# A change to a kernel

A Trainium2 kernel in Tile. Each change is traced through the code before it is run; then its result is given, and at the end why.

## The inputs

From the reference program:

~~~python
kernel_name = 'mk_xattn_ffn_d1_seqx_r4_08d96b'
~~~

The reference program's inputs, by name, type and shape:

~~~text
x: float32 [16, 256, 256]
ctx_1024: float32 [16, 256, 256]
L0_xattn_w_q: float32 [256, 256]
L0_xattn_w_k: float32 [256, 256]
L0_xattn_w_v: float32 [256, 256]
L0_xattn_w_o: float32 [256, 256]
L0_ffn_q_node_w: float32 [15, 256]
L0_ffn_q_node_b: float32 [15]
L0_ffn_q_w1: float32 [16, 256, 64]
L0_ffn_q_b1: float32 [16, 64]
L0_ffn_q_w2: float32 [16, 64, 256]
L0_ffn_q_b2: float32 [16, 256]
L0_ffn_k_node_w: float32 [15, 256]
L0_ffn_k_node_b: float32 [15]
L0_ffn_k_w1: float32 [16, 256, 64]
L0_ffn_k_b1: float32 [16, 64]
L0_ffn_k_w2: float32 [16, 64, 256]
L0_ffn_k_b2: float32 [16, 256]
L0_ffn_v_node_w: float32 [15, 256]
L0_ffn_v_node_b: float32 [15]
L0_ffn_v_w1: float32 [16, 256, 64]
L0_ffn_v_b1: float32 [16, 64]
L0_ffn_v_w2: float32 [16, 64, 256]
L0_ffn_v_b2: float32 [16, 256]
~~~

## The kernel

This version passes the check below. Parts that the changes do not touch are left out, as marked.

~~~python
from contextlib import ExitStack
import concourse.bass as bass
import concourse.tile as tile
from concourse import mybir
from concourse.masks import make_identity
from concourse._compat import with_exitstack
FP = mybir.dt.float32
BF = mybir.dt.bfloat16
I32 = mybir.dt.int32
AF = mybir.ActivationFunctionType
ALU = mybir.AluOpType
AX = mybir.AxisListType
P = 128
NB, S, D = 16, 256, 256
T = NB * S
NH, DH = 16, 16
HR = 32
G = P // HR
HCH = NH // G
NF, NL, NN, HW = 3, 16, 15, 64
PB = 2
TP = PB * S
NP = NB // PB
NT = TP // P
DC = D // P
HC = NL * HW // P
NJ = T // P + NL - 1
EPS = 1e-5
MASKED = -1e30
@with_exitstack
def xattn_ffn(ctx: ExitStack, tc: tile.TileContext, x, ctxT, wq, wk, wv, wo,
              node_w, node_b, w1, b1, w2, b2, out):
    nc = tc.nc
    PS = bass.MemoryType.PSUM
    ET = mybir.EngineType
    const = ctx.enter_context(tc.tile_pool(name="const", bufs=1))
    xs = [nc.dram_tensor(f"xs_{f}", (NL * (P + T), D), FP, kind="Internal").ap() for f in range(NF)]
    ys = [nc.dram_tensor(f"ys_{f}", (NJ * P, D), FP, kind="Internal").ap() for f in range(NF)]
    xres = const.tile([P, T // P, D], FP, tag="xres", name="xres")
    ident = const.tile([P, P], FP, tag="ident", name="ident")
    make_identity(nc, ident)
    later = const.tile([P, S], FP, tag="later", name="later")
# ... lines 43 to 45 left out
    own, first = [], []
    for e in range(2):
        for dst, n, row in ((own, DH, DH * e), (first, 1, DH * (1 - e))):
            t = const.tile([P, 1], FP, tag=f"rows{e}{n}", name=f"rows{e}{n}")
            with tc.tile_pool(name="setup", bufs=1) as pool:
                w = pool.tile([P, G, n], FP, tag=f"w{e}{n}", name=f"w{e}{n}")
# ... lines 52 to 57 left out
    for e in range(2):
        t = const.tile([P, 1], FP, tag=f"scaled{e}", name=f"scaled{e}")
        nc.vector.tensor_scalar(t, own[e], DH ** -0.5, None, ALU.mult)
        scaled.append(t)
    above = const.tile([P, P], BF, tag="above", name="above")
# ... lines 63 to 65 left out
    every = const.tile([P, P], BF, tag="every", name="every")
    nc.gpsimd.memset(every, 1.0)
    region = const.tile([P, NF, NL], FP, tag="region", name="region")
    nc.gpsimd.iota(region, pattern=[[0, NF], [P + T, NL]], base=P, channel_multiplier=0,
                   allow_small_or_imprecise_dtypes=True)
    number = const.tile([P, 1], FP, tag="number", name="number")
    nc.gpsimd.iota(number, pattern=[[0, 1]], base=0, channel_multiplier=1,
                   allow_small_or_imprecise_dtypes=True)
    leaves = const.tile([P, T // P, NF, NL], BF, tag="leaves", name="leaves")
    dest = const.tile([P, T // P, NF], FP, tag="dest", name="dest")
    dest_i = const.tile([P, T // P, NF], I32, tag="dest_i", name="dest_i")
    ones = const.tile([P, NT * NF, 1], FP, tag="ones", name="ones")
    nc.gpsimd.memset(ones, 1.0)
    parts = const.tile([P, 2 * NT], FP, tag="parts", name="parts")
    nc.gpsimd.memset(parts, -1.0 / D)
    eps = const.tile([P, 2 * NT], FP, tag="eps", name="eps")
    nc.gpsimd.memset(eps, EPS)
    tot = const.tile([P, NF * NL], FP, tag="tot", name="tot")
    follows = const.tile([P, NF, NL], FP, tag="follows", name="follows")
    nc.gpsimd.memset(follows, 1.0)
    nc.gpsimd.memset(follows[:, :, 0:1], 0.0)
    nb_sb = const.tile([P, 1], FP, tag="nb", name="nb_sb")
    nc.gpsimd.memset(nb_sb, 0.0)
    for e in range(2):
        nc.gpsimd.dma_start(out=nb_sb[HW * e:HW * e + NF * NN, :], in_=node_b.rearrange("o n -> n o"))
    leafw = ctx.enter_context(tc.tile_pool(name="leafw", bufs=2))
    AFTER = {"reuse_waits": "tile"}
    b1_sb = const.tile([HW, NF, NL // 2, 2], FP, tag="b1", name="b1_sb")
    for e in range(2):
        nc.gpsimd.dma_start(out=b1_sb[:, :, :, e],
                            in_=b1[e * HW:(e + 1) * HW, :].rearrange("h (f c) -> h f c", f=NF))
    w1_sb, w2_sb = {}, {}
    def leaf_weights(f, pool, engine):
        w1_sb[f] = pool.tile([P, DC, NL * HW], FP, tag="w1", name=f"w1_{f}")
        engine.dma_start(out=w1_sb[f], in_=w1[f].rearrange("(c p) n -> p c n", p=P))
        w2_sb[f] = pool.tile([HW + 1, NL, D], FP, tag="w2", name=f"w2_{f}")
        engine.dma_start(out=w2_sb[f][0:HW], in_=w2[f].rearrange("(l h) n -> h l n", h=HW))
        engine.dma_start(out=w2_sb[f][HW:HW + 1], in_=b2[f:f + 1])
    nc.scalar.preload_act_table_set("natural_log_exp_and_others")
    late = ctx.enter_context(tc.tile_pool(name="late", bufs=2))
    def first_stage(stack):
        one = stack.enter_context(tc.tile_pool(name="one", bufs=1))
        two = stack.enter_context(tc.tile_pool(name="two", bufs=2))
        three = stack.enter_context(tc.tile_pool(name="three", bufs=3))
        six = stack.enter_context(tc.tile_pool(name="six", bufs=6))
        ps = stack.enter_context(tc.tile_pool(name="ps_c", bufs=1, space=PS))
        banks = [[ps.tile([P, TP], FP, tag=f"b{i}{g}", name=f"bank{i}{g}") for g in range(G)] for i in range(2)]
        xts, cts = {}, {}
        def load_x(p):
            xts[p] = xres[:, p * NT:(p + 1) * NT, :]
            nc.sync.dma_start(out=xts[p], in_=x[p * TP:(p + 1) * TP, :].rearrange("(t p) d -> p t d", p=P))
        def load_ctx(p):
            cts[p] = two.tile([P, DC, TP], FP, tag="ctx", name=f"ctx_{p}")
            nc.sync.dma_start(out=cts[p], in_=ctxT[:, p * TP:(p + 1) * TP].rearrange("(c p) t -> p c t", p=P))
        load_x(0)
        load_ctx(0)
        def weight(name, src):
            t = one.tile([P, DC, src.shape[1]], FP, tag=name, name=name)
            nc.sync.dma_start(out=t, in_=src.rearrange("(c p) n -> p c n", p=P))
            return t
        wk_sb, wq_sb, wv_sb, wo_sb = (weight(n, w) for n, w in (("wk", wk), ("wq", wq), ("wv", wv), ("wo", wo)))
        nw_sb = one.tile([P, DC, HW], FP, tag="nw", name="nw")
# ... lines 128 to 130 left out
        for i in range(2):
            va = one.tile([P, NT, NH, HR], FP, tag=f"va{i}", name=f"va{i}")
# ... lines 133 to 135 left out
            mx = one.tile([P, 2, G, HR], FP, tag=f"mx{i}", name=f"mx{i}")
            nc.gpsimd.memset(mx, 0.0)
            mxs.append(mx)
        spots, used = [banks[0] + banks[1]], [0]
        def bank():
            used[0] += 1
            return spots[0][(used[0] - 1) % len(spots[0])]
        qTs, kTs, aTs, xns, xnTs, gos, ways, sofar = {}, {}, {}, {}, {}, {}, {}, {}
        sums = one.tile([P, 2 * NT], FP, tag="sums", name="sums")
        negm = one.tile([P, 2 * NT], FP, tag="negm", name="negm")
        squares = one.tile([P, 2 * NT], FP, tag="squares", name="squares")
        def add_up(p, tiles):
            for t in tiles:
                junk = two.tile([P, D], BF, tag="junka", name=f"junks_{p}_{t}")
                nc.scalar.activation(junk, xts[p][:, t, :], AF.Identity, accum_out=sums[:, t:t + 1])
        def means(a, b):
            nc.vector.tensor_tensor(negm[:, a:b], sums[:, a:b], parts[:, a:b], ALU.mult)
        def spread(k, p, tiles):
            for t in tiles:
                junk = two.tile([P, D], BF, tag="junka", name=f"junkq_{k}_{p}_{t}")
                nc.scalar.activation(junk, xts[p][:, t, :], AF.Square, bias=negm[:, 4 * k + t:4 * k + t + 1],
                                     accum_out=squares[:, 4 * k + t:4 * k + t + 1])
        scales, logs = {}, {}
        def roots(a, b, name):
            n = b - a
            ve = three.tile([P, 2 * NT], FP, tag="ve", name=f"ve{name}")[:, 0:n]
            nc.vector.scalar_tensor_tensor(ve, squares[:, a:b], 1.0 / D, eps[:, a:b], ALU.mult, ALU.add)
            ln = three.tile([P, 2 * NT], FP, tag="ln", name=f"ln{name}")[:, 0:n]
            nc.scalar.activation(ln, ve, AF.Ln)
            y = three.tile([P, 2 * NT], FP, tag="y0", name=f"y0{name}")[:, 0:n]
            nc.scalar.activation(y, ln, AF.Exp, scale=-0.5)
            logs[0] = ve, y
        def rstd(a, b, name):
            ve, y = logs[0]
            t = three.tile([P, 2 * NT], FP, tag="yt", name=f"yt{name}")[:, 0:b - a]
            nc.vector.tensor_tensor(t, ve, y, ALU.mult)
            nc.vector.scalar_tensor_tensor(t, t, -0.5, y, ALU.mult, ALU.mult)
            rs = two.tile([P, 2 * NT], FP, tag="rs", name=f"rs{name}")
            nc.vector.scalar_tensor_tensor(rs[:, a:b], t, 1.5, y, ALU.add, ALU.mult)
            nm = two.tile([P, 2 * NT], FP, tag="nm", name=f"nm{name}")
            nc.vector.tensor_tensor(nm[:, a:b], negm[:, a:b], rs[:, a:b], ALU.mult)
            scales[0] = rs, nm
        def normalise(k, p, tiles):
            kind = "ab"[k]
            if tiles[0] == 0:
                pool = late if k else one
                xns[kind, p] = pool.tile([P, NT, D], FP, tag="xn" + kind, name=f"xn{kind}{p}")
            rs, nm = scales[0]
            for t in tiles:
                i = 4 * k + t
                nc.gpsimd.tensor_scalar(xns[kind, p][:, t, :], xts[p][:, t, :], rs[:, i:i + 1], nm[:, i:i + 1],
                                        ALU.mult, ALU.add)
        def turn(kind, p, h):
            if h == 0:
                xnTs[kind, p] = one.tile([P, DC, TP], FP, tag="xnT" + kind, name=f"xnT{kind}_{p}")
            pt = bank().rearrange("p (c t) -> p c t", c=DC)
            for c in range(DC):
                for t in range(2):
                    nc.tensor.transpose(pt[:, c, t * P:(t + 1) * P], xns[kind, p][:, 2 * h + t, c * P:(c + 1) * P], ident)
            nc.scalar.copy(xnTs[kind, p][:, :, h * S:(h + 1) * S], pt)
        def project(p, m, w, src, dst, scale, bias):
            pk = bank()
            for d in range(DC):
                nc.tensor.matmul(pk, w[:, d, m * P:(m + 1) * P], src[:, d, :], start=(d == 0), stop=(d == DC - 1))
            for e in range(2):
                nc.scalar.activation(dst[:, 2 * m + e, :], pk, AF.Identity, scale=scale[e], bias=bias[e])
        def queries(p, m):
            if m == 0:
                qTs[p] = two.tile([P, HCH, TP], FP, tag="xqT", name=f"xqT_{p}")
            project(p, m, wq_sb, xnTs["a", p], qTs[p], scaled, (0.0, 0.0))
        def keys(p, m):
            if m == 0:
                kTs[p] = two.tile([P, HCH, TP], FP, tag="xkT", name=f"xkT_{p}")
                aTs[p] = two.tile([P, DC, TP], FP, tag="aT", name=f"aT_{p}")
            project(p, m, wk_sb, cts[p], kTs[p], own, first)
        def values(p, h):
            pv = bank()
            for t in range(2):
                for d in range(DC):
                    at = (2 * h + t) * P
                    nc.tensor.matmul(pv[:, t * D:(t + 1) * D], cts[p][:, d, at:at + P], wv_sb[:, d, :],
                                     start=(d == 0), stop=(d == DC - 1))
            nc.scalar.copy(vas[p % 2][:, 2 * h:2 * h + 2, :, 0:DH], pv.rearrange("p (t h d) -> p t h d", t=2, d=DH))
        def residual(p, h):
            po = bank()
            for t in range(2):
                for d in range(DC):
                    at = (2 * h + t) * P
                    nc.tensor.matmul(po[:, t * D:(t + 1) * D], aTs[p][:, d, at:at + P], wo_sb[:, d, :],
                                     start=(d == 0), stop=(d == DC - 1))
            for t in range(2):
                xt = xts[p][:, 2 * h + t, :]
                nc.vector.tensor_tensor_reduce(xt, po[:, t * D:(t + 1) * D], xt, 1.0, 0.0, ALU.add, ALU.add,
                                               sums[:, NT + 2 * h + t:NT + 2 * h + t + 1])
        turned_nodes, backs = {}, {}
        def nodes(p, a=0, n=NT):
            w = n // 2 * P
            pn = bank()[:, 0:w]
            for d in range(DC):
                for e in range(2):
                    at = a * P + e * w
                    nc.tensor.matmul(pn[HW * e:HW * e + HW], nw_sb[:, d, :], xnTs["b", p][:, d, at:at + w],
                                     start=(d == 0), stop=(d == DC - 1), skip_group_check=True)
            tn = one.tile([P, D], FP, tag="tn", name=f"tn_{p}_{a}")
            nc.scalar.activation(tn[:, 0:w], pn, AF.Identity, bias=nb_sb)
            turned_nodes[p, a] = tn
        def back(p, a=0, n=NT):
            tn = turned_nodes.pop((p, a))
            pt = bank()[:, 0:n * HW].rearrange("p (j r) -> p j r", r=P)
            for j in range(n // 2):
                nc.tensor.transpose(pt[:, j, :], tn[:, j * P:(j + 1) * P], ident)
            gos[p, a] = two.tile([P, NT, NF * NN], FP, tag="go", name=f"go_{p}_{a}")[:, 0:n]
            for e in range(2):
                nc.vector.tensor_scalar(gos[p, a][:, e * n // 2:(e + 1) * n // 2], pt[:, :, HW * e:HW * e + NF * NN], 0.0, None, ALU.is_ge)
        def route(p, levels, a=0, n=NT):
            t0 = p * NT + a
            go = gos[p, a].rearrange("p t (f n) -> p (t f) n", f=NF)
            for k in levels:
                if k == 8:
                    nxt = leaves[:, t0:t0 + n].rearrange("p t f (k e) -> p (t f) k e", e=2)
                else:
                    nxt = two.tile([P, NT * NF, k, 2], FP, tag=f"w{2 * k}", name=f"way{2 * k}_{p}_{a}")[:, 0:n * NF]
                way = ways.pop((p, a)) if k > 1 else ones[:, 0:n * NF]
                nc.vector.tensor_tensor(nxt[:, :, :, 1], way, go[:, :, k - 1:2 * k - 1], ALU.mult)
                nc.vector.tensor_tensor(nxt[:, :, :, 0], way, nxt[:, :, :, 1], ALU.subtract)
                ways[p, a] = nxt.rearrange("p t n e -> p t (n e)")
        def add_leaves(p, a=0, n=NT):
            t0 = p * NT + a
            for t in range(t0, t0 + n + (t0 + n == T // P - 2)):
                sofar[t] = six.tile([P, NF * NL], BF, tag="sofar", name=f"sofar_{t}")
                if t == 0:
                    nc.gpsimd.memset(sofar[t], 0.0)
                else:
                    nc.gpsimd.tensor_tensor(sofar[t], sofar[t - 1],
                                            leaves[:, t - 1].rearrange("p f l -> p (f l)"), ALU.add)
        rows = []
        ranks = {}
        def tile_leaves(t):
            return leaves[:, t].rearrange("p f l -> p (f l)")
        def totals():
            t = T // P - 2
            bank_of_totals = bank()
            for i, b in enumerate((sofar[t], tile_leaves(t), tile_leaves(t + 1))):
                nc.tensor.matmul(bank_of_totals[:, 0:NF * NL], every, b, start=(i == 0), stop=(i == 2))
            nc.vector.tensor_copy(tot, bank_of_totals[:, 0:NF * NL])
        def counts(p, a=0, n=NT):
# ... lines 282 to 289 left out
            rk = two.tile([P, NT, NF * NL], FP, tag="rk", name=f"rk_{t0}")[:, 0:n]
# ... lines 291 to 295 left out
        def places(p, a=0, n=NT):
            t0 = p * NT + a
            nc.vector.tensor_reduce(dest[:, t0:t0 + n].rearrange("p t f -> p (t f)"), ranks.pop((p, a)), AX.X, ALU.add)
            nc.vector.tensor_tensor(dest_i[:, t0:t0 + n], dest[:, t0:t0 + n], dest[:, t0:t0 + n], ALU.max)
            rows.extend((f, t0 + t, xns["b", p][:, a + t, :]) for f in range(NF) for t in range(n))
            rows.sort(key=lambda r: r[0] if r[1] >= (NP - 2) * NT else -1)
        scatters, ending = {f: [] for f in range(NF)}, [False]
        zero = one.tile([P, D], FP, tag="tn", name="zero")
        nc.gpsimd.memset(zero, 0.0)
        def zeros():
            for f in range(NF):
                z = nc.gpsimd.dma_start(out=xs[f].rearrange("(l r) d -> r l d", l=NL)[0:P],
                                        in_=zero.unsqueeze(1).to_broadcast([P, NL, D]))
                tc.add_to_no_dep_group(f"xs_{f}", z.ins)
                scatters[f].append(z)
        def send(n):
            if ending[0]:
                n = min(n, sum(f == 0 or t < (NP - 2) * NT for f, t, _ in rows))
            for f, t, row in rows[:n]:
                s = nc.gpsimd.indirect_dma_start(
                    out=xs[f], out_offset=bass.IndirectOffsetOnAxis(ap=dest_i[:, t, f:f + 1], axis=0),
                    in_=row, in_offset=None)
                if scatters[f]:
                    tc.declare_no_dep(s.ins, group=f"xs_{f}", reason="each token has a row of its own")
                tc.add_to_no_dep_group(f"xs_{f}", s.ins)
                scatters[f].append(s)
            del rows[:n]
        at2, probabilities = {}, {}
        def maxima(bk, p, b, c):
# ... lines 325 to 331 left out
            for g in range(G):
                for qt in range(2):
                    n = (qt + 1) * P
                    junk = two.tile([P, S], BF, tag="junk", name=f"junk_{p}_{b}_{c}_{qt}_{g}")
                    nc.vector.tensor_tensor_reduce(junk[:, 0:n], bk[g][:, qt * P:qt * P + n], later[:, S - n:], -1.0,
                                                   -MASKED, ALU.add, ALU.min, mxs[c % 2][:, qt, g, h:h + 1])
        def turn_max(bk, p, b, c):
            pm = bk[2][:, 0:S]
            for qt in range(2):
                nc.tensor.transpose(pm[:, qt * P:(qt + 1) * P], mxs[c % 2][:, qt].rearrange("p h r -> p (h r)"), ident)
            q = qTs[p][:, c, b * S:(b + 1) * S]
            nc.vector.tensor_tensor(q, pm, q, ALU.add)
        def probs(bk, p, b, c):
            q, k = qTs[p][:, c, b * S:(b + 1) * S], kTs[p][:, c, b * S:(b + 1) * S]
            for kt in range(2):
                for g in range(G):
                    r = slice(HR * g, HR * g + HR)
                    nc.tensor.matmul(bk[g][:, 0:3 * P].rearrange("p (k n) -> p k n", n=P)[:, kt:3 - kt:2 - kt, :],
                                     k[r, kt * P:(kt + 1) * P], q[r, kt * P:], start=True, stop=True)
            pT = two.tile([P, G, 3, P], FP, tag="pT", name=f"pT_{p}_{b}_{c}")
            pf = pT.rearrange("p g k n -> p g (k n)")
            for g in range(G):
                nc.scalar.activation(pf[:, g, :], bk[g][:, 0:3 * P], AF.Exp)
            probabilities[p, b, c] = pT
        def causal(p, b, c):
            pf = probabilities[p, b, c].rearrange("p g k n -> p g (k n)")
            nc.gpsimd.affine_select(out=pf[:, :, 0:S], in_=pf[:, :, 0:S], compare_op=ALU.is_ge, fill=0.0, base=0,
                                    pattern=[[0, G], [0, 2], [1, P]], channel_multiplier=-1)
        def weighted(bk, p, b, c):
# ... lines 361 to 368 left out
            tv = two.tile([P, S // HR, HR], FP, tag="tv", name=f"tv_{p}_{b}_{c}")
            nc.vector.transpose(tv.rearrange("p n r -> p (n r)"), av)
            rd = three.tile([P, S // HR], FP, tag="rd", name=f"rd_{p}_{b}_{c}")
            nc.vector.reciprocal(rd, tv[:, :, DH])
            m, e = divmod(c, 2)
            if e == 0:
                at2[b, m] = two.tile([P, S // HR, 2, DH], FP, tag="at2", name=f"at2_{p}_{b}_{m}")
# ... lines 376 to 378 left out
        def turned_back(p, b, c):
            m, e = divmod(c, 2)
            if e == 1:
                nc.vector.transpose(aTs[p][:, m, b * S:(b + 1) * S], at2[b, m].rearrange("p n e d -> p (n e d)"))
        STEPS = PB * HCH
# ... lines 384 to 387 left out
            def put(i, where, f, *args):
                plan[i][where].append(lambda: f(*args))
            def norm(i, k, q, tiles, name):
                a, b = 4 * k + tiles[0], 4 * k + tiles[-1] + 1
                put(i, 2, means, a, b)
                put(i, 2, spread, k, q, tiles)
                put(i, 2, roots, a, b, name)
                put(i, 2, rstd, a, b, name)
                put(i, 2, normalise, k, q, tiles)
# ... lines 397 to 498 left out
        LATER = {2: lambda: leaf_weights(0, leafw, nc.gpsimd), 12: lambda: leaf_weights(1, leafw, nc.gpsimd), 6: zeros}
# ... lines 500 to 544 left out
        def finish():
            send(len(rows))
            ending[0] = False
            return scatters, lambda: send(1), [xns["b", p] for p in range(NP - 2, NP)]
        return finish
    def tables(pool, psum):
        shape = [P, NF, NL]
        flat = lambda t: t.rearrange("p f l -> p (f l)")
        cnt = pool.tile(shape, I32, tag="cnt", name="cnt")
        nc.vector.tensor_scalar(flat(cnt), tot, float(P - 1), None, ALU.add)
        nc.vector.tensor_scalar(cnt, cnt, 7, None, ALU.logical_shift_right)
        end = pool.tile(shape, FP, tag="end", name="end")
        nc.vector.tensor_tensor_scan(flat(end), flat(follows), flat(cnt), 0.0, ALU.mult, ALU.add)
        past = pool.tile([P, NF, NL + 1], FP, tag="past", name="past")
        nc.vector.memset(past[:, :, 0:1], 1.0)
        nc.vector.tensor_scalar(past[:, :, 1:], end, number, None, ALU.is_le)
        shift = pool.tile(shape, FP, tag="shift", name="shift")
        nc.vector.scalar_tensor_tensor(flat(shift), flat(end), float(P), tot, ALU.mult, ALU.subtract)
        nc.vector.tensor_tensor(shift, shift, region, ALU.subtract)
        begin = pool.tile(shape, FP, tag="begin", name="begin")
        nc.vector.scalar_tensor_tensor(begin, number.to_broadcast([P, NF * NL]).rearrange("p (f l) -> p f l", l=NL),
                                       float(P), shift, ALU.mult, ALU.subtract)
        mine = pool.tile(shape, FP, tag="mine", name="mine")
        nc.vector.tensor_tensor(mine, past[:, :, 0:NL], past[:, :, 1:], ALU.subtract)
        tab = pool.tile([P, 2, NF], FP, tag="tab", name="tab")
        nc.vector.tensor_reduce(tab[:, 0, :], past[:, :, 1:NL], AX.X, ALU.add)
        rows = []
        for f in range(NF):
            own = pool.tile([P, NL], FP, tag=f"own{f}", name=f"own{f}")
            nc.vector.tensor_tensor_reduce(own, begin[:, f, :], mine[:, f, :], 1.0, 0.0, ALU.mult, ALU.add,
                                           tab[:, 1, f:f + 1])
            pr = psum.tile([1, 2, P // 2], FP, tag="h", name=f"prow_{f}")
            for i in range(2):
                nc.tensor.matmul(pr[:, i, :], tab[:, i, f:f + 1], ident[:, 0:P // 2], start=True, stop=True)
            row = pool.tile([1, 2, P // 2], I32, tag=f"row{f}", name=f"row{f}")
            nc.vector.tensor_copy(row, pr)
            rows.append(row)
        return rows, shift
    def second_stage(stack, scatters, send_one, rest):
        one = stack.enter_context(tc.tile_pool(name="f_one", bufs=1, **AFTER))
        three = stack.enter_context(tc.tile_pool(name="f_three", bufs=3, **AFTER))
        six = stack.enter_context(tc.tile_pool(name="f_six", bufs=6, **AFTER))
        ten = stack.enter_context(tc.tile_pool(name="f_ten", bufs=10, **AFTER))
        ps = stack.enter_context(tc.tile_pool(name="ps_f", bufs=2, space=PS, **AFTER))
        leaf_weights(2, one, nc.sync)
        NBUF = 4
        ws1_all = one.tile([P, NBUF, DC, P], FP, tag="ws1", name="ws1")
        hT_all = one.tile([HW + 1, NBUF, P], FP, tag="hT", name="hT")
        nc.gpsimd.memset(ws1_all[:, :, :, HW:], 0.0)
        nc.gpsimd.memset(hT_all[HW:], 1.0)
        ws1 = [ws1_all[:, i] for i in range(NBUF)]
        hT = [hT_all[:, i] for i in range(NBUF)]
        row, shift = tables(one, ps)
        spot_i = const.tile([P, NF, T // P], I32, tag="spot_i", name="spot_i")
        spot_of.append(spot_i)
        def spots(f):
            own = one.tile([P, T // P, NL], FP, tag="own", name=f"own_{f}")
            nc.vector.tensor_tensor(own, leaves[:, :, f, :],
                                    shift[:, f, :].unsqueeze(1).to_broadcast([P, T // P, NL]), ALU.mult)
            spot = one.tile([P, T // P], FP, tag="spot", name=f"spot_{f}")
            nc.vector.tensor_reduce(spot, own, AX.X, ALU.add)
            nc.vector.tensor_tensor(spot_i[:, f, :], spot, dest[:, :, f], ALU.add)
        why = "worked out on chip from counts, and clamped"
        work = [(f, j) for f in range(NF) for j in range(NJ)]
        xTs, ys_ps = {}, {}
        def fetch(i):
            f, j = work[i]
            at = nc.values_load(row[f][0:1, 1, j:j + 1], engines=[ET.SP], min_val=0, max_val=NL * (P + T) - P,
                                skip_runtime_bounds_check_because=why)
            xt = ten.tile([P, D], FP, tag="xt", name=f"xt_{f}_{j}")
            ld = nc.sync.dma_start(out=xt, in_=xs[f][bass.ds(at, P), :])
            for s in scatters[f]:
                tc.add_manual_dep(ld.ins, s.ins.name, mybir.DependencyInfo(
                    mybir.DependencyClass.Sync, mybir.DependencyReason.DATA), reason="any token may be read")
            return xt
        leaf_of = {}
        tick = one.tile([1, 1], FP, tag="tick", name="tick")
        def leaf(i, engine):
            f, j = work[i]
            return nc.values_load(row[f][0:1, 0, j:j + 1], engines=[engine], min_val=0, max_val=NL - 1,
                                  skip_runtime_bounds_check_because=why)
        def staged(i):
            f, j = work[i]
            w = w1_sb[f].rearrange("p c (l h) -> p c l h", h=HW)
            nc.vector.tensor_copy(ws1[i % NBUF][:, :, 0:HW],
                                  w[:, :, bass.ds(leaf(i, ET.DVE), 1), :].rearrange("p c l h -> p c (l h)"))
            leaf_of[i] = leaf(i, ET.PE)
        def turn(i, xt):
            if i % 2 == 0:
                xTs[i // 2] = ps.tile([P, 2, DC, P], FP, tag="x", name=f"px_{i}")
            pt = xTs[i // 2]
            for c in range(DC):
                nc.tensor.transpose(pt[:, i % 2, c, :], xt[:, c * P:(c + 1) * P], ident)
            if i % 2 or i == len(work) - 1:
                n = i % 2 + 1
                xT = three.tile([P, 2, DC, P], FP, tag="xT", name=f"xT_{i}")
                nc.scalar.copy(xT[:, 0:n], pt[:, 0:n])
                xTs[i // 2] = xT
        def layer1(i):
            ph = ps.tile([P, P], FP, tag="h", name=f"ph_{i}")
            w = ws1[i % NBUF]
            for c in range(DC):
                nc.tensor.matmul(ph, w[:, c, :], xTs[i // 2][:, i % 2, c, :], start=(c == 0), stop=(c == DC - 1))
            f, j = work[i]
            nc.scalar.activation(hT[i % NBUF][0:HW], ph[0:HW], AF.Relu,
                                 bias=b1_sb[:, f].rearrange("h c e -> h (c e)")[:, bass.ds(leaf(i, ET.Activation), 1)])
        def layer2(i):
            f, j = work[i]
            if j % 2 == 0:
                ys_ps[f, j // 2] = ps.tile([P, 2, D], FP, tag="y", name=f"py_{f}_{j}")
            py = ys_ps[f, j // 2]
            nc.tensor.matmul(py[:, j % 2, :], hT[i % NBUF],
                             w2_sb[f][:, bass.ds(leaf_of.pop(i), 1), :].rearrange("h l d -> h (l d)"),
                             start=True, stop=True)
            if j % 2 or j == NJ - 1:
                n = j % 2 + 1
                y = six.tile([P, 2, D], FP, tag="y", name=f"y_{f}_{j}")
                nc.vector.tensor_copy(y[:, 0:n], py[:, 0:n])
                j0 = j - j % 2
                nc.sync.dma_start(out=ys[f][j0 * P:(j + 1) * P, :].rearrange("(t p) d -> p t d", p=P), in_=y[:, 0:n])
        AHEAD = 9
        fetched = {i: fetch(i) for i in range(AHEAD)}
        for i in range(len(work) + 4):
            if i + AHEAD < len(work):
                fetched[i + AHEAD] = fetch(i + AHEAD)
            if i in (NJ, NJ + 4, NJ + 8):
                spots((i - NJ) // 4)
            if i < len(work):
                staged(i)
                turn(i, fetched.pop(i))
            if 0 <= i - 2 < len(work):
                layer1(i - 2)
            if 0 <= i - 3 < len(work):
                layer2(i - 3)
            f, j = divmod(i, NJ)
            if f == 0 and i % 2 == 0 and 4 <= i < 40 or 0 < f < NF and j >= 7 and j % 5:
                nc.gpsimd.tensor_copy(tick, hT[(i - 2) % NBUF][0:1, 0:1])
                if f == 0:
                    send_one()
                else:
                    next(rest, None)
        assert next(rest, rest) is rest
    def gathers(pool, sent):
        for f in range(2):
            old = [w1_sb[f].rearrange("p c (t d) -> p (c t) d", d=D)] + (sent if f else [])
            old = [t[:, i] for t in old for i in range(t.shape[1])]
            room = 2 * NB - len(old)
            for t in range(2 * NB):
                got[f, t] = gather(pool.tile([P, D], FP, tag=f"g{f}", bufs=room, name=f"g_{f}_{t}") if t < room
                                   else old[t - room], f, t)
                yield
    def gather(g, f, t):
        nc.gpsimd.indirect_dma_start(
            out=g, out_offset=None, in_=ys[f],
            in_offset=bass.IndirectOffsetOnAxis(ap=spot_of[0][:, f, t:t + 1], axis=0))
        return g
    def third_stage(stack, pool):
        two = stack.enter_context(tc.tile_pool(name="a_two", bufs=2, **AFTER))
        three = stack.enter_context(tc.tile_pool(name="a_three", bufs=3, **AFTER))
        ps = stack.enter_context(tc.tile_pool(name="ps_a", bufs=2, space=PS, **AFTER))
        def v(t):
            if t < n:
                got[2, t] = gather(pool.tile([P, D], FP, tag="g2", bufs=6, name=f"g_2_{t}"), 2, t)
        def turn(b, f):
            pt = ps.tile([P, DC, S], FP, tag="t", name=f"pt_{f}_{b}")
            for i in range(2):
                g = got.pop((f, 2 * b + i))
                for c in range(DC):
                    nc.tensor.transpose(pt[:, c, i * P:(i + 1) * P], g[:, c * P:(c + 1) * P], ident)
            tT = two.tile([P, DC, S], FP, tag=f"T{f}", name=f"T_{f}_{b}")
            (nc.scalar.copy if f else nc.vector.tensor_copy)(tT, pt)
            return tT
        def probs(b, qt, qT, kT):
            pz = ps.tile([P, S], FP, tag="z", name=f"pz_{b}_{qt}")
            for d in range(DC):
                nc.tensor.matmul(pz, qT[:, d, qt * P:(qt + 1) * P], kT[:, d, :],
                                 start=(d == 0), stop=(d == DC - 1))
            mx = three.tile([P, 1], FP, tag="fmx", name=f"fmx_{b}_{qt}")
            nc.vector.tensor_reduce(mx, pz, AX.X, ALU.max)
            nc.vector.tensor_scalar(mx, mx, -D ** -0.5, None, ALU.mult)
            pr = three.tile([P, S], FP, tag="pr", name=f"pr_{b}_{qt}")
            den = three.tile([P, 1], FP, tag="den", name=f"den_{b}_{qt}")
            nc.scalar.activation(pr, pz, AF.Exp, bias=mx, scale=D ** -0.5, accum_out=den)
            rd = three.tile([P, 1], FP, tag="frd", name=f"frd_{b}_{qt}")
            nc.vector.reciprocal(rd, den)
            return pr, rd
        def turned(b, qt, pr):
            pt = ps.tile([P, 2, P], FP, tag="u", name=f"ptf_{b}_{qt}")
            for kt in range(2):
                nc.tensor.transpose(pt[:, kt, :], pr[:, kt * P:(kt + 1) * P], ident)
            pT = two.tile([P, 2, P], FP, tag="fpT", name=f"fpT_{b}_{qt}")
            nc.scalar.copy(pT, pt)
            return pT
        def result(b, qt, pT, rd, v):
            t = 2 * b + qt
            po = ps.tile([P, D], FP, tag="o", name=f"po3_{t}")
            for kt in range(2):
                nc.tensor.matmul(po, pT[:, kt, :], v[kt], start=(kt == 0), stop=(kt == 1))
            ot = three.tile([P, D], FP, tag="ot", name=f"ot_{t}")
            nc.vector.scalar_tensor_tensor(ot, po, rd, xres[:, t, :], ALU.mult, ALU.add)
            nc.sync.dma_start(out=out[t * P:(t + 1) * P, :], in_=ot)
# ... lines 746 to 749 left out
        for i in range(n + 2):
            b, qt = divmod(i, 2)
            v(i + 2)
            if i < n:
                made[i] = probs(b, qt, *turns[b])
                if b + 1 < NB:
                    turns.setdefault(b + 1, []).append(turn(b + 1, qt))
            if 0 < i <= n:
                pTs[i - 1] = turned(*divmod(i - 1, 2), made[i - 1][0])
# ... lines 759 to 765 left out
        with tc.manual_schedule(engines={ET.PE, ET.DVE, ET.Activation, ET.Pool}):
            finish = first_stage(stack)
        scatters, send_one, sent = finish()
    pool = ctx.enter_context(tc.tile_pool(name="gather", bufs=2, **AFTER))
    rest = gathers(pool, sent)
    with ExitStack() as stack:
        with tc.manual_schedule(engines={ET.PE, ET.DVE, ET.Pool}):
            second_stage(stack, scatters, send_one, rest)
    with tc.manual_schedule(engines={ET.PE, ET.Pool}):
        third_stage(ctx, pool)
def kernel(**inputs):
    import numpy as np
    import concourse.bacc as bacc
    from concourse.bass_utils import run_bass_kernel_spmd
    def laid(a):
        return np.ascontiguousarray(np.asarray(a))
    f = [{n: np.asarray(inputs[f"L0_ffn_{k}_{n}"]) for n in
          ("node_w", "node_b", "w1", "b1", "w2", "b2")} for k in "qkv"]
    arrays = {
        "x": laid(np.asarray(inputs["x"]).reshape(T, D)),
        "ctxT": laid(np.asarray(inputs["ctx_1024"]).reshape(T, D).T),
        "wq": laid(np.asarray(inputs["L0_xattn_w_q"]).T),
        "wk": laid(np.asarray(inputs["L0_xattn_w_k"]).T),
        "wv": laid(np.asarray(inputs["L0_xattn_w_v"]).T),
        "wo": laid(np.asarray(inputs["L0_xattn_w_o"]).T),
        "node_w": laid(np.concatenate([w["node_w"] for w in f]).T),
        "node_b": laid(np.concatenate([w["node_b"] for w in f])[None]),
        "w1": laid(np.stack([w["w1"].transpose(1, 0, 2).reshape(D, NL * HW) for w in f])),
        "b1": laid(np.stack([w["b1"].reshape(HC, P) for w in f]).reshape(NF * HC, P).T),
        "w2": laid(np.stack([w["w2"].reshape(NL * HW, D) for w in f])),
        "b2": laid(np.stack([w["b2"] for w in f])),
    }
    nc = bacc.Bacc("TRN2", target_bir_lowering=False, num_devices=1)
    args = [nc.dram_tensor(f"in_{n}", a.shape, mybir.dt.from_np(a.dtype), kind="ExternalInput").ap()
            for n, a in arrays.items()]
    args.append(nc.dram_tensor("out", (T, D), FP, kind="ExternalOutput").ap())
    with tile.TileContext(nc) as tc:
        xattn_ffn(tc, *args)
    r = run_bass_kernel_spmd(nc, [{f"in_{n}": a for n, a in arrays.items()}], core_ids=[0])
    return np.asarray(r.results[0]["out"]).reshape(NB, S, D)
~~~

## The check

Each version is built for the chip and then run in the instruction-level simulator with its race detector on. The run must end, and the outputs must be finite and agree with the reference within bounds. A version can fail by a data race, a semaphore race, a deadlock, NaN or inf, wrong values, a read of memory that it has not written, or a refusal by the build. The simulator fills memory that was never written with NaN and refuses most reads of bytes that still belong to an earlier tile. Tile gives a tile its slot at its first write; tiles of one tag take their slots in the order in which the code first writes them, while other ready work may be reordered; a deadlock over slots is found when the kernel is built.

## Change 1, to the kernel above

~~~diff
--- before.py
+++ after.py
@@ -24,7 +24,8 @@
 NT = TP // P
 DC = D // P
 HC = NL * HW // P
-NJ = T // P + NL - 1
+NJ = T // P + NL // 2
+NJ1 = NJ - NL // 2
 EPS = 1e-5
 MASKED = -1e30
 @with_exitstack
@@ -68,8 +69,14 @@
     region = const.tile([P, NF, NL], FP, tag="region", name="region")
     nc.gpsimd.iota(region, pattern=[[0, NF], [P + T, NL]], base=P, channel_multiplier=0,
                    allow_small_or_imprecise_dtypes=True)
-    number = const.tile([P, 1], FP, tag="number", name="number")
-    nc.gpsimd.iota(number, pattern=[[0, 1]], base=0, channel_multiplier=1,
+    number = []
+    for e, (base, by) in enumerate(((0, 1), (2 * NJ - 1, -1))):
+        t = const.tile([P, 1], FP, tag=f"number{e}", name=f"number{e}")
+        nc.gpsimd.iota(t, pattern=[[0, 1]], base=base, channel_multiplier=by,
+                       allow_small_or_imprecise_dtypes=True)
+        number.append(t)
+    name_of = const.tile([P, 2, NL], FP, tag="name_of", name="name_of")
+    nc.gpsimd.iota(name_of, pattern=[[0, 2], [1, NL]], base=0, channel_multiplier=0,
                    allow_small_or_imprecise_dtypes=True)
     leaves = const.tile([P, T // P, NF, NL], BF, tag="leaves", name="leaves")
     dest = const.tile([P, T // P, NF], FP, tag="dest", name="dest")
@@ -81,19 +88,22 @@
     eps = const.tile([P, 2 * NT], FP, tag="eps", name="eps")
     nc.gpsimd.memset(eps, EPS)
     tot = const.tile([P, NF * NL], FP, tag="tot", name="tot")
-    follows = const.tile([P, NF, NL], FP, tag="follows", name="follows")
+    follows = const.tile([P, NF, 2, NL], FP, tag="follows", name="follows")
     nc.gpsimd.memset(follows, 1.0)
-    nc.gpsimd.memset(follows[:, :, 0:1], 0.0)
+    nc.gpsimd.memset(follows[:, :, :, 0:1], 0.0)
+    past = const.tile([P, NF, 2, NL + 1], FP, tag="past", name="past")
+    nc.gpsimd.memset(past[:, :, :, 0:1], 1.0)
     nb_sb = const.tile([P, 1], FP, tag="nb", name="nb_sb")
     nc.gpsimd.memset(nb_sb, 0.0)
     for e in range(2):
         nc.gpsimd.dma_start(out=nb_sb[HW * e:HW * e + NF * NN, :], in_=node_b.rearrange("o n -> n o"))
     leafw = ctx.enter_context(tc.tile_pool(name="leafw", bufs=2))
     AFTER = {"reuse_waits": "tile"}
-    b1_sb = const.tile([HW, NF, NL // 2, 2], FP, tag="b1", name="b1_sb")
-    for e in range(2):
-        nc.gpsimd.dma_start(out=b1_sb[:, :, :, e],
-                            in_=b1[e * HW:(e + 1) * HW, :].rearrange("h (f c) -> h f c", f=NF))
+    b1_sb = const.tile([P, NF, NL // 2, 2], FP, tag="b1", name="b1_sb")
+    for h in range(2):
+        for e in range(2):
+            nc.gpsimd.dma_start(out=b1_sb[h * HW:(h + 1) * HW, :, :, e],
+                                in_=b1[e * HW:(e + 1) * HW, :].rearrange("h (f c) -> h f c", f=NF))
     w1_sb, w2_sb = {}, {}
     def leaf_weights(f, pool, engine):
         w1_sb[f] = pool.tile([P, DC, NL * HW], FP, tag="w1", name=f"w1_{f}")
@@ -548,45 +558,55 @@
             return scatters, lambda: send(1), [xns["b", p] for p in range(NP - 2, NP)]
         return finish
     def tables(pool, psum):
-        shape = [P, NF, NL]
-        flat = lambda t: t.rearrange("p f l -> p (f l)")
-        cnt = pool.tile(shape, I32, tag="cnt", name="cnt")
-        nc.vector.tensor_scalar(flat(cnt), tot, float(P - 1), None, ALU.add)
-        nc.vector.tensor_scalar(cnt, cnt, 7, None, ALU.logical_shift_right)
+        shape = [P, NF, 2, NL]
+        flat = lambda t: t.rearrange("p f k l -> p (f k l)")
+        per = lambda t: t.rearrange("p (f l) -> p f l", f=NF)
+        H = P // 2
+        up = pool.tile(shape, I32, tag="up", name="up")
+        for k in range(2):
+            nc.vector.tensor_scalar(up[:, :, k, :], per(tot), float((k + 1) * H - 1), None, ALU.add)
+        nc.vector.tensor_scalar(up, up, 7, None, ALU.logical_shift_right)
+        cnt = pool.tile(shape, FP, tag="cnt", name="cnt")
+        nc.vector.tensor_scalar(cnt[:, :, 0, :], up[:, :, 0, :], 2.0, None, ALU.mult)
+        nc.vector.tensor_tensor(cnt[:, :, 1, :], up[:, :, 1, :], up[:, :, 0, :], ALU.subtract)
         end = pool.tile(shape, FP, tag="end", name="end")
         nc.vector.tensor_tensor_scan(flat(end), flat(follows), flat(cnt), 0.0, ALU.mult, ALU.add)
-        past = pool.tile([P, NF, NL + 1], FP, tag="past", name="past")
-        nc.vector.memset(past[:, :, 0:1], 1.0)
-        nc.vector.tensor_scalar(past[:, :, 1:], end, number, None, ALU.is_le)
-        shift = pool.tile(shape, FP, tag="shift", name="shift")
-        nc.vector.scalar_tensor_tensor(flat(shift), flat(end), float(P), tot, ALU.mult, ALU.subtract)
-        nc.vector.tensor_tensor(shift, shift, region, ALU.subtract)
+        begun = pool.tile(shape, FP, tag="begun", name="begun")
+        nc.vector.tensor_tensor(begun, end, cnt, ALU.subtract)
+        for k in range(2):
+            nc.vector.tensor_scalar(past[:, :, k, 1:], end[:, :, k, :], number[k], None, ALU.is_le)
+        mine = end
+        nc.vector.tensor_tensor(mine, past[:, :, :, 0:NL], past[:, :, :, 1:], ALU.subtract)
+        shift = pool.tile([P, NF, NL], FP, tag="shift", name="shift")
+        nc.vector.scalar_tensor_tensor(shift, begun[:, :, 0, :], float(H), region, ALU.mult, ALU.subtract)
         begin = pool.tile(shape, FP, tag="begin", name="begin")
-        nc.vector.scalar_tensor_tensor(begin, number.to_broadcast([P, NF * NL]).rearrange("p (f l) -> p f l", l=NL),
-                                       float(P), shift, ALU.mult, ALU.subtract)
-        mine = pool.tile(shape, FP, tag="mine", name="mine")
-        nc.vector.tensor_tensor(mine, past[:, :, 0:NL], past[:, :, 1:], ALU.subtract)
+        nc.vector.scalar_tensor_tensor(begin[:, :, 0, :], number[0].to_broadcast([P, NF * NL])
+                                       .rearrange("p (f l) -> p f l", f=NF), float(H), shift, ALU.mult, ALU.subtract)
+        nc.vector.scalar_tensor_tensor(begin[:, :, 1, :], cnt[:, :, 0, :], float(H), region, ALU.mult, ALU.add)
         tab = pool.tile([P, 2, NF], FP, tag="tab", name="tab")
-        nc.vector.tensor_reduce(tab[:, 0, :], past[:, :, 1:NL], AX.X, ALU.add)
         rows = []
         for f in range(NF):
-            own = pool.tile([P, NL], FP, tag=f"own{f}", name=f"own{f}")
-            nc.vector.tensor_tensor_reduce(own, begin[:, f, :], mine[:, f, :], 1.0, 0.0, ALU.mult, ALU.add,
-                                           tab[:, 1, f:f + 1])
-            pr = psum.tile([1, 2, P // 2], FP, tag="h", name=f"prow_{f}")
+            own = pool.tile([P, 2, 2, NL], FP, tag="own_tab", name=f"own_tab{f}")
+            for i, of in enumerate((name_of, begin[:, f])):
+                nc.vector.tensor_tensor_reduce(own[:, i], of, mine[:, f], 1.0, 0.0, ALU.mult, ALU.add,
+                                               tab[:, i, f:f + 1])
+            pr = psum.tile([1, 2, 2 * NJ], FP, tag="r", bufs=1, name=f"prow_{f}")
             for i in range(2):
-                nc.tensor.matmul(pr[:, i, :], tab[:, i, f:f + 1], ident[:, 0:P // 2], start=True, stop=True)
-            row = pool.tile([1, 2, P // 2], I32, tag=f"row{f}", name=f"row{f}")
+                nc.tensor.matmul(pr[:, i, :], tab[:, i, f:f + 1], ident[:, 0:2 * NJ], start=True, stop=True)
+            row = pool.tile([1, 2, 2 * NJ], I32, tag=f"row{f}", name=f"row{f}")
             nc.vector.tensor_copy(row, pr)
             rows.append(row)
-        return rows, shift
+        more = pool.tile([P, NF, NL], FP, tag="more", name="more")
+        nc.vector.tensor_scalar(more, begun[:, :, 1, :], -float(H), float(H * (2 * NJ - 1)), ALU.mult, ALU.add)
+        nc.vector.tensor_tensor(more, more, begin[:, :, 1, :], ALU.subtract)
+        nc.vector.tensor_tensor(more, more, shift, ALU.subtract)
+        return rows, shift, begin[:, :, 1, :], more
     def second_stage(stack, scatters, send_one, rest):
         one = stack.enter_context(tc.tile_pool(name="f_one", bufs=1, **AFTER))
         three = stack.enter_context(tc.tile_pool(name="f_three", bufs=3, **AFTER))
         six = stack.enter_context(tc.tile_pool(name="f_six", bufs=6, **AFTER))
         ten = stack.enter_context(tc.tile_pool(name="f_ten", bufs=10, **AFTER))
         ps = stack.enter_context(tc.tile_pool(name="ps_f", bufs=2, space=PS, **AFTER))
-        leaf_weights(2, one, nc.sync)
         NBUF = 4
         ws1_all = one.tile([P, NBUF, DC, P], FP, tag="ws1", name="ws1")
         hT_all = one.tile([HW + 1, NBUF, P], FP, tag="hT", name="hT")
@@ -594,41 +614,55 @@
         nc.gpsimd.memset(hT_all[HW:], 1.0)
         ws1 = [ws1_all[:, i] for i in range(NBUF)]
         hT = [hT_all[:, i] for i in range(NBUF)]
-        row, shift = tables(one, ps)
+        row, shift, limit, more = tables(one, ps)
         spot_i = const.tile([P, NF, T // P], I32, tag="spot_i", name="spot_i")
         spot_of.append(spot_i)
         def spots(f):
-            own = one.tile([P, T // P, NL], FP, tag="own", name=f"own_{f}")
-            nc.vector.tensor_tensor(own, leaves[:, :, f, :],
-                                    shift[:, f, :].unsqueeze(1).to_broadcast([P, T // P, NL]), ALU.mult)
+            wide = [P, T // P, NL]
+            of = lambda t: t[:, f, :].unsqueeze(1).to_broadcast(wide)
+            own = one.tile(wide, FP, tag="own", name=f"own_{f}")
             spot = one.tile([P, T // P], FP, tag="spot", name=f"spot_{f}")
-            nc.vector.tensor_reduce(spot, own, AX.X, ALU.add)
-            nc.vector.tensor_tensor(spot_i[:, f, :], spot, dest[:, :, f], ALU.add)
+            yield nc.vector.tensor_tensor(own, dest[:, :, f].unsqueeze(2).to_broadcast(wide), of(limit), ALU.is_ge)
+            yield nc.vector.tensor_tensor(own, own, of(more), ALU.mult)
+            yield nc.vector.tensor_tensor(own, own, of(shift), ALU.add)
+            yield nc.vector.tensor_tensor(own, own, leaves[:, :, f, :], ALU.mult)
+            yield nc.vector.tensor_reduce(spot, own, AX.X, ALU.add)
+            yield nc.vector.tensor_tensor(spot_i[:, f, :], spot, dest[:, :, f], ALU.add)
         why = "worked out on chip from counts, and clamped"
-        work = [(f, j) for f in range(NF) for j in range(NJ)]
+        order = [j for k in range(NJ - NJ1) for j in (4 * k, 4 * k + 1, 4 * k + 2, 4 * k + 3, NJ1 + k)]
+        work = [(f, j) for f in range(NF) for j in order]
         xTs, ys_ps = {}, {}
+        def halves(j):
+            return range(2 if j >= NJ1 else 1)
         def fetch(i):
             f, j = work[i]
-            at = nc.values_load(row[f][0:1, 1, j:j + 1], engines=[ET.SP], min_val=0, max_val=NL * (P + T) - P,
-                                skip_runtime_bounds_check_because=why)
             xt = ten.tile([P, D], FP, tag="xt", name=f"xt_{f}_{j}")
-            ld = nc.sync.dma_start(out=xt, in_=xs[f][bass.ds(at, P), :])
-            for s in scatters[f]:
-                tc.add_manual_dep(ld.ins, s.ins.name, mybir.DependencyInfo(
-                    mybir.DependencyClass.Sync, mybir.DependencyReason.DATA), reason="any token may be read")
+            n = P // len(halves(j))
+            for e in halves(j):
+                at = nc.values_load(row[f][0:1, 1, 2 * j + e:2 * j + e + 1], engines=[ET.SP], min_val=0,
+                                    max_val=NL * (P + T) - P, skip_runtime_bounds_check_because=why)
+                ld = nc.sync.dma_start(out=xt[e * n:(e + 1) * n], in_=xs[f][bass.ds(at, n), :])
+                for s in scatters[f]:
+                    tc.add_manual_dep(ld.ins, s.ins.name, mybir.DependencyInfo(
+                        mybir.DependencyClass.Sync, mybir.DependencyReason.DATA), reason="any token may be read")
             return xt
-        leaf_of = {}
+        leaf_of, second = {}, {}
         tick = one.tile([1, 1], FP, tag="tick", name="tick")
-        def leaf(i, engine):
+        def leaf(i, e, engine):
             f, j = work[i]
-            return nc.values_load(row[f][0:1, 0, j:j + 1], engines=[engine], min_val=0, max_val=NL - 1,
+            return nc.values_load(row[f][0:1, 0, 2 * j + e:2 * j + e + 1], engines=[engine], min_val=0, max_val=NL - 1,
                                   skip_runtime_bounds_check_because=why)
         def staged(i):
             f, j = work[i]
             w = w1_sb[f].rearrange("p c (l h) -> p c l h", h=HW)
-            nc.vector.tensor_copy(ws1[i % NBUF][:, :, 0:HW],
-                                  w[:, :, bass.ds(leaf(i, ET.DVE), 1), :].rearrange("p c l h -> p c (l h)"))
-            leaf_of[i] = leaf(i, ET.PE)
+            for e in halves(j):
+                l = leaf(i, e, ET.DVE)
+                nc.vector.tensor_copy(ws1[i % NBUF][:, :, e * HW:(e + 1) * HW],
+                                      w[:, :, bass.ds(l, 1), :].rearrange("p c l h -> p c (l h)"))
+            leaf_of[i] = leaf(i, 0, ET.PE)
+            if j >= NJ1:
+                second[i] = one.tile([HW + 1, D], FP, tag="second", name=f"second_{i}")
+                nc.vector.tensor_copy(second[i], w2_sb[f][:, bass.ds(l, 1), :].rearrange("h l d -> h (l d)"))
         def turn(i, xt):
             if i % 2 == 0:
                 xTs[i // 2] = ps.tile([P, 2, DC, P], FP, tag="x", name=f"px_{i}")
@@ -646,29 +680,41 @@
             for c in range(DC):
                 nc.tensor.matmul(ph, w[:, c, :], xTs[i // 2][:, i % 2, c, :], start=(c == 0), stop=(c == DC - 1))
             f, j = work[i]
-            nc.scalar.activation(hT[i % NBUF][0:HW], ph[0:HW], AF.Relu,
-                                 bias=b1_sb[:, f].rearrange("h c e -> h (c e)")[:, bass.ds(leaf(i, ET.Activation), 1)])
+            n = P // len(halves(j))
+            b = b1_sb[:, f].rearrange("h c e -> h (c e)")
+            for e in halves(j):
+                r = slice(e * HW, (e + 1) * HW)
+                nc.scalar.activation(hT[i % NBUF][0:HW, e * n:(e + 1) * n], ph[r, e * n:(e + 1) * n], AF.Relu,
+                                     bias=b[r, bass.ds(leaf(i, e, ET.Activation), 1)])
         def layer2(i):
             f, j = work[i]
-            if j % 2 == 0:
-                ys_ps[f, j // 2] = ps.tile([P, 2, D], FP, tag="y", name=f"py_{f}_{j}")
-            py = ys_ps[f, j // 2]
-            nc.tensor.matmul(py[:, j % 2, :], hT[i % NBUF],
-                             w2_sb[f][:, bass.ds(leaf_of.pop(i), 1), :].rearrange("h l d -> h (l d)"),
-                             start=True, stop=True)
-            if j % 2 or j == NJ - 1:
-                n = j % 2 + 1
+            k = j % 2 if j < NJ1 else 0
+            if k == 0:
+                ys_ps[0] = ps.tile([P, 2, D], FP, tag="y", name=f"py_{f}_{j}")
+            py = ys_ps[0]
+            n = P // len(halves(j))
+            l = leaf_of.pop(i)
+            for e in halves(j):
+                nc.tensor.matmul(py[e * n:(e + 1) * n, k, :], hT[i % NBUF][:, e * n:(e + 1) * n],
+                                 second[i] if e else w2_sb[f][:, bass.ds(l, 1), :].rearrange("h l d -> h (l d)"),
+                                 start=True, stop=True, skip_group_check=(n < P))
+            if k or j >= NJ1:
+                n = k + 1
                 y = six.tile([P, 2, D], FP, tag="y", name=f"y_{f}_{j}")
                 nc.vector.tensor_copy(y[:, 0:n], py[:, 0:n])
-                j0 = j - j % 2
+                j0 = j - k
                 nc.sync.dma_start(out=ys[f][j0 * P:(j + 1) * P, :].rearrange("(t p) d -> p t d", p=P), in_=y[:, 0:n])
+        SPOTS, placing = {20: 0, NJ + 20: 1, NJ + 28: 2}, [iter(())]
         AHEAD = 9
         fetched = {i: fetch(i) for i in range(AHEAD)}
         for i in range(len(work) + 4):
             if i + AHEAD < len(work):
                 fetched[i + AHEAD] = fetch(i + AHEAD)
-            if i in (NJ, NJ + 4, NJ + 8):
-                spots((i - NJ) // 4)
+            if i == 8:
+                leaf_weights(2, one, nc.sync)
+            if i in SPOTS:
+                placing[0] = spots(SPOTS[i])
+            next(placing[0], None)
             if i < len(work):
                 staged(i)
                 turn(i, fetched.pop(i))
@@ -677,13 +723,12 @@
             if 0 <= i - 3 < len(work):
                 layer2(i - 3)
             f, j = divmod(i, NJ)
-            if f == 0 and i % 2 == 0 and 4 <= i < 40 or 0 < f < NF and j >= 7 and j % 5:
+            if f == 0 and i % 2 == 0 and 4 <= i or 0 < f < NF and j % 5 and (j > 5 or f == 2):
                 nc.gpsimd.tensor_copy(tick, hT[(i - 2) % NBUF][0:1, 0:1])
                 if f == 0:
                     send_one()
                 else:
-                    next(rest, None)
-        assert next(rest, rest) is rest
+                    next(rest)
     def gathers(pool, sent):
         for f in range(2):
             old = [w1_sb[f].rearrange("p c (t d) -> p (c t) d", d=D)] + (sent if f else [])
@@ -698,7 +743,7 @@
             out=g, out_offset=None, in_=ys[f],
             in_offset=bass.IndirectOffsetOnAxis(ap=spot_of[0][:, f, t:t + 1], axis=0))
         return g
-    def third_stage(stack, pool):
+    def third_stage(stack, pool, rest):
         two = stack.enter_context(tc.tile_pool(name="a_two", bufs=2, **AFTER))
         three = stack.enter_context(tc.tile_pool(name="a_three", bufs=3, **AFTER))
         ps = stack.enter_context(tc.tile_pool(name="ps_a", bufs=2, space=PS, **AFTER))
@@ -750,6 +795,8 @@
         for i in range(n + 2):
             b, qt = divmod(i, 2)
             v(i + 2)
+            if i % 3 == 2:
+                next(rest, None)
             if i < n:
                 made[i] = probs(b, qt, *turns[b])
                 if b + 1 < NB:
@@ -769,10 +816,10 @@
     pool = ctx.enter_context(tc.tile_pool(name="gather", bufs=2, **AFTER))
     rest = gathers(pool, sent)
     with ExitStack() as stack:
-        with tc.manual_schedule(engines={ET.PE, ET.DVE, ET.Pool}):
+        with tc.manual_schedule(engines={ET.PE, ET.DVE, ET.Pool, ET.SP}):
             second_stage(stack, scatters, send_one, rest)
     with tc.manual_schedule(engines={ET.PE, ET.Pool}):
-        third_stage(ctx, pool)
+        third_stage(ctx, pool, rest)
 def kernel(**inputs):
     import numpy as np
     import concourse.bacc as bacc
~~~

### Trace

1. Hunks in order.
- Constants: `NJ` goes from 47 to 32 + 8 = 40, and `NJ1` is 32.
- Const tiles: `number` becomes two [P,1] tiles, `name_of` is new, and `follows` and `past` gain a k axis.
- `b1_sb` grows to 128 partitions, filled by four DMAs.
- `tables` is rewritten in half-tile units of H = 64. It adds PSUM tag `r` with bufs=1 and tag `own_tab`.
- `leaf_weights(2, ...)` moves to trip 8.
- `spots` becomes a generator of six DVE instructions.
- `work` follows `order`. `fetch`, `staged`, `layer1` and `layer2` split tiles with j >= 32 into two halves, with a new tile `second`.
- The pacing of `send_one` and `rest` changes, `third_stage` drains `rest`, and SP joins the manual schedule.

2. Slot counts. `up` is (tot+63)>>7 and (tot+127)>>7. With tot = 128q + r:
- r = 0 gives q, q.
- r = 1..64 gives q, q+1.
- r = 65..127 gives q+1, q+1.

So `cnt0` = 2·up0 and `cnt1` is 1 only for r in 1..64. Half units per leaf are ceil(tot/64). Their sum is at most 64 + 16·63/64, so 79, under 2·NJ = 80. Half slots run downward from 79, at most 16 of them, so they stay in 64..79, which is j >= 32. Full tiles may spill past j = 31, and there both halves carry the same leaf. The capacity holds.

3. Scan and selection. `follows` is 0 at the start of each (f,k) run, so `end` restarts there. `past[..., 0:1]` is 1 from the gpsimd memset, and the rest is written by the two `is_le` instructions. `mine` is 1 where begun <= number < end. `mine = end` overwrites `end` only after `begun` and `past` were taken from it. Partitions 80..127 give finite numbers, which `ident[:, 0:2 * NJ]` multiplies by zero. A slot that nobody owns gets leaf 0 and start row 0, inside the zeroed rows of region 0.

4. PSUM. Tags x, h and y take two banks each. `r` is 2·80·4 = 640 bytes, so one bank. Seven of eight are used.

5. `spots`. For dest >= limit, the sum is dest + more + shift = dest − begin1 + 64·(79 − begun1), the first row of that half slot. Otherwise it is dest + 64·begun0 − region, which is 64·begun0 + rank. The other leaves are multiplied by zero in `leaves`. `fetch` uses columns 2j and 2j+1, and `ys` row 128j + 64e agrees with this.

6. Half tiles. At i = 4, j = 32. `staged` writes both 64-column halves of `ws1[0]` and, with `l` left at e = 1, copies the second leaf into `second`. `layer1` takes ph[64:128], columns 64:128, with bias rows 64:128, which the h = 1 DMAs wrote. `layer2` writes py[64:128] from hT[:, 64:128], M = 64, so it starts on a legal quadrant. It touches other quadrants than e = 0, so `start` clears nothing of the first half. Later full tiles reuse `ws1` with stale upper columns, but they read only ph[0:64]. `second` has one slot: its reader for i = 4 is issued in trip 7, and its next writer in trip 9. This closes.

7. Output pairing. `order` gives 0,1,2,3,32,4,5,... Pairs are adjacent in j and in issue order, and j >= 32 stands alone with k = 0. Last trip: j = 39 writes rows 4992..5119 of 5120.

8. Pacing. Sends happen at i = 4,6,...,38, which is 18 trips for 16 rows if eight tiles of f = 1 and f = 2 remain. f = 1 is finished at i = 18, and its first fetch is traced in trip 31. f = 2 is finished at i = 34, and its first fetch comes in trip 71. So `scatters[f]` is complete in both cases. For `rest`, f = 1 gives 28 and f = 2 gives 32, so 60 of 64, and bare `next(rest)` never runs dry. Gathers of f = 1 begin at i = 86. The last `layer2` of f = 1 is in trip 82, and `spots(1)` ends at trip 65. Gathers of f = 0 begin at i = 46, after trip 42. The last four come at third-stage trips 2, 5, 8 and 11, before blocks 14 and 15 need them.

9. SP in program order. fetch(i+9) takes the slot of tile i−1 out of ten, whose transposes are already issued on PE. The y store at trip i follows `layer2(i-3)`. PE needs no later SP instruction for either. The weights for f = 2, requested at trip 8, are first needed at trip 80. No cycle is seen. The space total cannot be formed from the printed lines, and the growth is a few KiB at most.

10. Which rows of `xs` does `fetch` read? The old formula was begin = number·P − end·P + tot + region, so the last tile ended exactly at region + tot and the padding lay in front of the tokens. `zeros` writes `xs[f].rearrange(...)[0:P]`, the first 128 rows of each 4224-row region, exactly where that padding fell. The old form also fixes the tokens at [region, region + tot).

11. The new form is `shift` = 64·begun0 − region and begin0 = 64·number − shift = region + 64·(number − begun0). Tiles now start at the first token and run forward. Example: tot = 200, so q = 1, r = 72, up0 = 2. The tiles read region..region+255, but tokens end at region+199, so 56 rows lie past them. Second example: tot = 260 has r = 4 and one half slot, `begin1` = region + 256. It reads 64 rows, of which 4 are tokens.

12. Who writes rows region+tot onward? `send` scatters one row per token. `zeros` covers only the 128 rows before `region`, and the diff leaves it alone. The next region's zeros start at region + T, far away for an ordinary count. No printed line writes the tail. `xs` is an Internal DRAM tensor, so the tail holds the simulator's NaN fill. Any leaf whose count is not a multiple of 64 meets this, which is nearly every leaf.

13. Spread of the NaN. It enters `xt`, goes through the PE transpose into `xT`, then `ph`, `hT`, `py` and `ys`. If the transpose passes values unchanged, the NaN stays in padding columns, and `spots` never names those rows. If it is evaluated as a product with the identity, NaN·0 spreads to all tokens of the tile. Either way NaN is in matmul operands and results on the way, beginning with the first tiles of f = 0. The only escape is a simulator indifferent to NaN in rows that are discarded.

14. Weighing. Slot arithmetic, half-tile operands, PSUM banks, generator counts and scatter dependencies all close. The one open fault is the move of the padding from in front of the tokens, where `zeros` writes, to behind them, where nothing writes. It depends on the data and not on the schedule, and is met at the first partly filled tile. It could be reported as a read of unwritten memory, but since the fill is NaN and the DMA just carries it, NaN on the way is the likelier first report. The forecast is a failure by NaN.

Verdict before the run: it produces NaN or inf (chance of passing: 27 in 100).

### Result

The version produced NaN or inf.

~~~text
NonfiniteError: xs_0 has 3840 nan elements, 11.71875%
~~~

## Trying a fix

Steps 10 to 12 found it: 3840 NaN elements of xs_0 are 15 rows of D = 256, and 11.71875% makes the read one 128-row tile. A repair can put the padding, at most 63 rows, back before `region`, where `zeros` writes, for full and half tiles alike.

~~~diff
--- before.py
+++ after.py
@@ -579,9 +579,13 @@
         nc.vector.tensor_tensor(mine, past[:, :, :, 0:NL], past[:, :, :, 1:], ALU.subtract)
         shift = pool.tile([P, NF, NL], FP, tag="shift", name="shift")
-        nc.vector.scalar_tensor_tensor(shift, begun[:, :, 0, :], float(H), region, ALU.mult, ALU.subtract)
         begin = pool.tile(shape, FP, tag="begin", name="begin")
+        base = begin[:, :, 1, :]
+        nc.vector.tensor_tensor(base, cnt[:, :, 0, :], cnt[:, :, 1, :], ALU.add)
+        nc.vector.scalar_tensor_tensor(base, base, -float(H), per(tot), ALU.mult, ALU.add)
+        nc.vector.tensor_tensor(base, base, region, ALU.add)
+        nc.vector.scalar_tensor_tensor(shift, begun[:, :, 0, :], float(H), base, ALU.mult, ALU.subtract)
         nc.vector.scalar_tensor_tensor(begin[:, :, 0, :], number[0].to_broadcast([P, NF * NL])
                                        .rearrange("p (f l) -> p f l", f=NF), float(H), shift, ALU.mult, ALU.subtract)
-        nc.vector.scalar_tensor_tensor(begin[:, :, 1, :], cnt[:, :, 0, :], float(H), region, ALU.mult, ALU.add)
+        nc.vector.scalar_tensor_tensor(base, cnt[:, :, 0, :], float(H), base, ALU.mult, ALU.add)
         tab = pool.tile([P, 2, NF], FP, tag="tab", name="tab")
         rows = []
~~~

With `base` = region + tot − 64·(cnt0 + cnt1), each leaf's last slot ends at region + tot and the first starts at most 63 rows before `region`, inside the zeroed 128. `shift`, `limit` and `more` follow from `base`, so `spots` stays consistent. `base` borrows half of `begin`, so no space is added. The remaining risk is a later fault, in the half-tile operands or the third stage, that the early stop hid; a pass is likelier. Chance of passing: 82 in 100.

The patched version passed the check.

The run confirms that the NaN read is gone and that no second fault stood behind it in the simulator; the patched version was not run on a chip. The patch cures the fault, and half tiles and pacing stay as the change made them. It adds three vector instructions to `tables`. The new `shift` and the new half-slot start were not tested apart. Clearing the tail in `zeros` instead would need order against the scatters: where the tail begins depends on the counts, so a fixed clear would also cover rows that tokens take, and the scatters are declared free of dependencies on `zeros`.

## Why change 1 failed

The rule comes from the stated check: memory that no write reached is NaN. A float32 block read by DMA from an Internal DRAM tensor such as `xs`, when it is longer than the data, therefore passes only where some write has filled its padding rows before the read. Before the change the earlier `shift`, made from `end` and `tot`, kept each leaf's padding on the side that `zeros` fills.

On a chip the tail rows hold leftovers. `spots` names none of their results, and both layers keep tokens apart. Whether a NaN would spread through the transpose is left open here; it was not run.

The trace in hindsight. The forecast was right. Steps 10 to 12 decided it, and the patched version bears them out.

Step 5: "the first row of that half slot" is false. The sum dest − begin1 + 64·(79 − begun1) is the token's own row in that slot, and only a token with dest = begin1 gets the first row.

Step 14: "the DMA just carries it" is likely false: the message names `xs_0`, the DRAM source, with the size of one fetch, so the check likely objected there. By the same reading, step 13's "Either way NaN is in matmul operands and results on the way" is likely false, since the run likely stopped before any matmul took the NaN. Its doubt about spread through the transpose was therefore not needed, and stays open.

Step 3's rule for `mine` fails where `number[1]` is negative, in partitions 80..127: `past[..., 0:1]` stays 1, so `mine` is 1 for leaf 0 of k = 1. It does no harm, since `ident[:, 0:2 * NJ]` is zero in those rows.

These counts hold on recount: 79 half units, 7 banks, 18 send trips, 28 + 32 gathers, 56 tail rows. Step 9's space remark rested on an unformed total; the run shows that the space sufficed.

To carry over. When a change alters the start row of block reads over ragged regions, compute which side of the data the padding rows fall on, and find the write that fills those rows before the read.
